# A change to a kernel

A Trainium2 kernel in raw Bass. Each change is traced through the code before it is run; then its result is given, and at the end why.

## The inputs

The reference program's inputs, by name, type and shape:

~~~text
x: float32 [64, 32, 512]
ctx_1024: float32 [64, 257, 512]
mask_Bx1x1xS2_fk0: float32 [64, 1, 1, 257]
L0_xattn_Wq: float32 [512, 512]
L0_xattn_bq: float32 [512]
L0_xattn_Wk: float32 [512, 512]
L0_xattn_bk: float32 [512]
L0_xattn_Wv: float32 [512, 512]
L0_xattn_bv: float32 [512]
L0_xattn_Wo: float32 [512, 512]
L0_xattn_bo: float32 [512]
L0_attn_in_proj_w: float32 [512, 2048]
L0_attn_conv_w: float32 [1024, 1, 4]
L0_attn_conv_b: float32 [1024]
L0_attn_x_proj_w: float32 [1024, 33]
L0_attn_dt_w: float32 [1024]
L0_attn_dt_b: float32 [1024]
L0_attn_A_log: float32 [1024, 16]
L0_attn_D: float32 [1024]
L0_attn_out_proj_w: float32 [1024, 512]
L0_ffn_w1: float32 [2048, 512]
L0_ffn_b1: float32 [2048]
L0_ffn_w2: float32 [512, 2048]
L0_ffn_b2: float32 [512]
~~~

## The kernel

This version passes the check below. Parts that the changes do not touch are left out, as marked.

~~~python
from contextlib import ExitStack
import concourse.bass as bass
import numpy as np
from concourse import mybir
P = 128
ALU = mybir.AluOpType
ACT = mybir.ActivationFunctionType
AX = mybir.AxisListType
F32 = mybir.dt.float32
BF16 = mybir.dt.bfloat16
RMAX = bass.bass_isa.ReduceOp.max
B, S, D = 64, 32, 512
# ... lines 13 to 32 left out
def perceiver_kernel(nc, x, ctx_kv, mask, Wq, bq, Wk, bk, Wv, bv, Wo, bo, Win, conv_w, conv_b, Wx,
# ... lines 34 to 44 left out
    with ExitStack() as ctx:
        def sem(name):
            return ctx.enter_context(nc.semaphore(name))
# ... lines 48 to 68 left out
        bqkv = sb("bqkv", [P, 3, DC])
        convw = sb("convw", [P, IC, TAPS])
        chan = sb("chan", [P, 4, IC])
        A_sb = sb("A_sb", [P, IC, NS])
        consts = sb("consts", [P, 4])
        x1 = sb("x1", [P, D])
        xn2T = sb("xn2T", [P, DC, P])
        xn3T = sb("xn3T", [P, DC, P])
        before_mamba = taken[0]
        xs = sb("xs", [P, IC, P])
        zs = sb("zs", [P, IC, P])
        dt = sb("dt", [P, IC, P])
        u = sb("u", [P, IC, P])
        bcd = sb("bcd", [2 * NS + 1, P])
        before_rows = taken[0]
        BC = sb("BC", [P, 2 * NS + 1, P])
        x2 = sb("x2", [P, D])
        xpad_flat = sb("xpad", [P, IC * BT * (S + TAPS - 1)])
        xD = sb("xD", [P, IC, P])
        stats = sb("stats", [P, 3, 12])
        ln_out = sb("ln_out", [P, 3, D])
        before_attention = taken[0]
        ctx_sb = sb("ctx_sb", [P, 2, D])
        ctxT = sb("ctxT", [P, DC, KF])
        lastT = sb("lastT", [P, DC, B])
        KT = sb("KT", [P, DC, KEYS + 1])
        V = sb("V", [P, 2, D])
        maskb = sb("maskb", [P, KEYS])
        maskn = sb("maskn", [P, KEYS])
        Pr = sb("Pr", [P, DC, KEYS])
        PT = sb("PT", [P, 2, DC, P])
        Q = sb("Q", [P, HC, P])
        oT = sb("oT", [P, DC, P])
        soft = sb("soft", [P, 3, DC])
        x_sb = sb("x_sb", [P, D])
        xbo = sb("xbo", [P, D])
        xnT = sb("xnT", [P, DC, P])
        sb("apart", [P, 800])
        dA = sb("dA", [P, 2, NS * BT, S])
        hb = sb("hb", [P, NS, P])
        xpad = xpad_flat[:].rearrange("p (e s) -> p e s", s=S + TAPS - 1)
        soft_tmp = xpad_flat[:, 0:IC * P].rearrange("p (c q) -> p c q", q=P)
        last_vT = ln_out[:, 2, 0:DC * B].rearrange("p (m b) -> p m b", b=B)
        bias_rows = ln_out[0:B, 1, :]
        hb_words = hb[:].rearrange("p n q -> p (n q)").bitcast(BF16)
        first.close()
        staging = ExitStack()
        WORDS = 4 * IC * P
        staging.enter_context(nc.sbuf_tensor("under", [P, before_mamba // 4], F32))
        wstage = [staging.enter_context(nc.sbuf_tensor("wstage0", [P, WORDS], F32))]
        staging.enter_context(nc.sbuf_tensor("between", [P, (before_rows - before_mamba) // 4 - WORDS], F32))
        wstage.append(staging.enter_context(nc.sbuf_tensor("wstage1", [P, WORDS], F32)))
        staging.close()
        second = ExitStack()
        def sc(name, shape, dt=F32):
            return second.enter_context(nc.sbuf_tensor(name, shape, dt))
        h_sb = sc("h_sb", [P, FC, NT * P])
        spacer = before_attention + 256 - 4 * FC * NT * P
        sc("spacer", [P, spacer // 4])
        w1qT = sc("w1qT", [P, DC, FF], BF16)
        w2qT = sc("w2qT", [P, FC, D], BF16)
        second.close()
        third = ExitStack()
        def sd(name, shape, dt=F32):
            return third.enter_context(nc.sbuf_tensor(name, shape, dt))
        sd("below", [P, FC * NT * P + spacer // 4 + FC * D])
        xblk = sd("xblk", [P, DC, TB])
        hq = sd("hq", [P, 2, FC, P], BF16)
        xq = sd("xq", [P, NT * P // TB, DC, TB], BF16)
        fmx = sd("fmx", [P, NT * FC // 4])
        third.close()
        w1q = h_sb[:, 2:4, :].rearrange("p a b -> p (a b)").bitcast(BF16).rearrange("p (i d) -> p i d", d=D)
        w2q = h_sb[:, 0:2, :].rearrange("p a b -> p (a b)").bitcast(BF16).rearrange("p (j f) -> p j f", f=FF)
        tail = w1qT[:, :, :].rearrange("p a b -> p (a b)").bitcast(F32).rearrange("p (n d) -> p n d", d=D)
        srow, brow = tail[:, 0, :], tail[:, 1, :]
        x2r, orow = tail[:, 2:6, :], tail[:, 6:8, :]
        kv_loaded = sem("kv_loaded")
        early_loaded = sem("early_loaded")
        w_loaded = sem("w_loaded")
        setup_own = sem("setup_own")
# ... lines 149 to 154 stand in the diff
        setup_act = sem("setup_act")
        last_rows = sem("last_rows")
        lastT_psum = sem("lastT_psum")
        lastT_copied = sem("lastT_copied")
        last_psum = sem("last_psum")
        last_vT_ready = sem("last_vT_ready")
        wo_loaded = sem("wo_loaded")
        bias_psum = sem("bias_psum")
        bias_ready = sem("bias_ready")
        bias_stored = sem("bias_stored")
        bias_loaded = sem("bias_loaded")
        ctx_loaded = sem("ctx_loaded")
        mask_loaded = sem("mask_loaded")
        mask_scaled = sem("mask_scaled")
        ctxT_psum = sem("ctxT_psum")
        ctxT_copied = sem("ctxT_copied")
        k_psum = sem("k_psum")
        k_copied = sem("k_copied")
        v_psum = sem("v_psum")
        v_copied = sem("v_copied")
        x1_part = sem("x1_part")
        qk_psum = sem("qk_psum")
        scored = sem("scored")
        exp_done = sem("exp_done")
        recip_done = sem("recip_done")
        p_ready = sem("p_ready")
        pt_psum = sem("pt_psum")
        pt_copied = sem("pt_copied")
        pt1_copied = sem("pt1_copied")
        o_psum = sem("o_psum")
        o_copied = sem("o_copied")
        wo_psum = sem("wo_psum")
        x1_ready = sem("x1_ready")
        x_loaded = sem("x_loaded")
        xbo_ready = sem("xbo_ready")
        xnT_psum = sem("xnT_psum")
        xnT_copied = sem("xnT_copied")
        q_psum = sem("q_psum")
        q_ready = sem("q_ready")
        ln_stat = [sem(f"ln_stat{i}") for i in range(3)]
        ln_rstd = [sem(f"ln_rstd{i}") for i in range(3)]
        ln_done = [sem(f"ln_done{i}") for i in range(3)]
        xn2T_psum = sem("xn2T_psum")
        xn2T_copied = sem("xn2T_copied")
        in_psum = sem("in_psum")
        xpad_ready = sem("xpad_ready")
        xpad_zeroed = sem("xpad_zeroed")
        zs_ready = sem("zs_ready")
        tap_done = sem("tap_done")
        conv_done = sem("conv_done")
        xs_ready = sem("xs_ready")
        bcd_psum = sem("bcd_psum")
        bcd_copied = sem("bcd_copied")
        bcd_stored = sem("bcd_stored")
        dtrow_loaded = sem("dtrow_loaded")
        bc_loaded = [sem("b_loaded"), sem("c_loaded")]
        dt_step = sem("dt_step")
        dt_act = sem("dt_act")
        u_ready = sem("u_ready")
        dA_ready = sem("dA_ready")
        scan_step = sem("scan_step")
        sum_step = sem("sum_step")
        xsD_ready = sem("xsD_ready")
        y_step = sem("y_step")
        y_ready = sem("y_ready")
        out_psum = sem("out_psum")
        x2_ready = sem("x2_ready")
        x1_kept = sem("x1_kept")
        x2_stored = sem("x2_stored")
        max_step = sem("max_step")
        xn3T_psum = sem("xn3T_psum")
        xn3T_copied = sem("xn3T_copied")
        xn3_stored = sem("xn3_stored")
        wf_loaded = [sem(f"wf_loaded{i}") for i in range(4)]
        w_max = sem("w_max")
        w_scaled = sem("w_scaled")
        w_quantised = sem("w_quantised")
        wq_stored = [sem(f"wq_stored{i}") for i in range(4)]
        wq_loaded = [sem("w1q_loaded"), sem("w2q_loaded")]
        fstep = sem("fstep")
        fpool = sem("fpool")
        sw2_stored = sem("sw2_stored")
        sw2_loaded = sem("sw2_loaded")
        wT_psum = sem("wT_psum")
        wT_copied = sem("wT_copied")
        xb_loaded = sem("xb_loaded")
        xq_step = sem("xq_step")
        h_psum = sem("h_psum")
        h_ready = sem("h_ready")
        h_maxed = sem("h_maxed")
        hr_step = sem("hr_step")
        hq_ready = sem("hq_ready")
        y_psum = sem("y_psum")
        row_step = sem("row_step")
        row_prep = sem("row_prep")
        xb_ready = sem("xb_ready")
        b1_loaded = sem("b1_loaded")
        f_scaled = sem("f_scaled")
        fmax_step = sem("fmax_step")
        o_ready = sem("o_ready")
        x2_loaded = [sem(f"x2_loaded{q}") for q in range(4)]
        out_stored = [sem("out_stored0"), sem("out_stored1")]
        block = ctx.enter_context(nc.Block())
        FINISH = {(0, "a"): range(14, 15), (0, "b"): range(15, 17), (0, "c"): range(17, 21), (0, "e"): range(21, 22),
                  (1, "a"): range(22, 23), (1, "b"): range(23, 25), (1, "c"): range(25, 27), (1, "d"): range(27, 28),
                  (2, "a"): range(28, 29), (2, "b"): range(29, 31), (2, "c"): range(31, 32)}
        BEGIN = {(2, "w"): range(0, 1), (2, "d"): range(1, 2), (2, "e"): range(2, 4), (3, "a"): range(4, 5),
                 (3, "b"): range(5, 7), (3, "c"): range(7, 9), (3, "d"): range(9, 11), (3, "e"): range(11, 14)}
        FINISH_DECAYS = {(0, "t"): ((5, 0), (5, 1)), (0, "w"): ((6, 0),), (1, "m"): ((6, 1),),
                         (1, "w"): ((7, 0),), (1, "d"): ((7, 1),)}
        BEGIN_DECAYS = {(2, "p"): ((0, 0), (0, 1)), (2, "w"): ((1, 0), (1, 1)), (3, "m"): ((2, 0),), (3, "p"): ((2, 1),),
                        (3, "w"): ((3, 0), (3, 1)), (3, "e"): ((4, 0), (4, 1))}
        def schedule(part, engine):
            part.load_context(0)
            part.kv_transpose(0, 0)
            part.load_context(1)
            part.kv_values(0, 0)
            part.kv_values(0, 1)
            part.kv_keys(0, None, None, None, None, False)
            part.keys_copy(0, 0)
            part.keys_copy(0, 1)
            part.load_x(0)
            part.ln_q(0)
            part.ln_q_rows(0)
            part.q_transpose(0)
            part.q_product(0)
            part.q_spread(0)
            def interval(ta, tm, to, more):
                here, front, back = ta is not None, tm is not None, to is not None
                for b in range(BT):
                    following = here and (b < BT - 1 or more)
                    g = ta * BT + b if here else None
                    keys = DC * (g + 2) if following else 0
                    def place(name):
                        if back:
                            part.decays(to, FINISH_DECAYS.get((b, name), ()))
                            part.scans(to, FINISH.get((b, name), ()))
                        if front:
                            part.decays(tm, BEGIN_DECAYS.get((b, name), ()))
                            part.scans(tm, BEGIN.get((b, name), ()))
                        if not front and not back:
                            part.weights_prepare(b, name)
                    if b == 0 and front:
                        part.x1_write(tm)
                    if b == 0 and here:
                        part.load_bias(ta)
                        part.residual(ta)
                    if here:
                        part.scores(g, ta, b, to)
                    if following:
                        part.kv_transpose(g + 1, ta + 2 if b == BT - 1 else 0)
                        if not isinstance(g, int) or g + 2 < B:
                            part.load_context(g + 2)
                    if b == 0 and here and more:
                        part.load_x(ta + 1)
                    if b == 0 and front:
                        part.mamba_norm(tm)
                        if not here:
                            part.weights_load()
                    if b == 1 and here and more:
                        part.ln_q(ta + 1)
                    place("a")
                    if here:
                        part.softmax(g)
                    place("m")
                    if b == 0 and front:
                        part.mamba_rows(tm)
                    if b == 2 and front:
                        part.rows_load(tm, 0)
                        part.mamba_steps(tm)
                    if b == 2 and here and more:
                        part.ln_q_rows(ta + 1)
                    if b == 3 and back:
                        part.out_rows(to)
                    if b == 3 and here and more:
                        part.q_product(ta + 1)
                        part.q_spread(ta + 1)
                    if following:
                        part.kv_keys(g + 1, b, ta, tm, to, more)
                        part.keys_copy(g + 1, 0)
                    if here:
                        part.normalise(g)
                    if following:
                        part.keys_copy(g + 1, 1)
                    place("k")
                    if b == 0 and front:
                        part.mamba_transpose(tm, keys)
                        part.mamba_in(tm, keys)
                    place("t")
                    if b == 0 and front:
                        part.mamba_pad(tm)
                        if not here:
                            part.weights_transpose(0)
                    if b == 2 and front:
                        part.mamba_softplus(tm)
                        part.mamba_gate(tm, keys)
                    place("b")
                    if here:
                        part.transpose_p(g)
                    if b == 0 and front:
                        part.mamba_taps(tm)
                    if b == 1 and front:
                        part.mamba_silu(tm)
                        if not here:
                            part.weights_transpose(1)
                    place("p")
                    if b == 2 and front:
                        part.rows_load(tm, 1)
                    if following:
                        part.kv_values(g + 1, 0)
                    place("c")
                    if b == 0 and front:
                        part.mamba_conv(tm)
                    if b == 2 and back:
                        part.mamba_gated(to)
                    if b == 2 and front:
                        part.mamba_dt(tm)
                    if here:
                        part.weigh_values(g, ta, b)
                    if b == 2 and here and not front:
                        part.bias_table()
                    place("w")
                    if b == 2 and front:
                        part.mamba_skip(tm)
                    if b == 2 and back:
                        part.mamba_out(to)
                    if following:
                        part.kv_values(g + 1, 1)
                    if b == 2 and here and more:
                        part.q_transpose(ta + 1)
                    if b == 2 and front:
                        part.gate_silu(tm)
                    place("d")
                    if b == 1 and front:
                        part.mamba_bcd(tm, keys)
                    if b == 2 and back:
                        part.out_sum(to)
                        part.out_norm(to)
                    place("e")
                    if b == 3 and front:
                        part.mamba_keep(tm)
                    if b == 3 and back:
                        part.out_transpose(to, keys)
                    if b == 3 and here:
                        part.wo_product(ta, keys)
            interval(0, None, None, True)
            interval(1, 0, None, True)
            interval(2, 1, 0, True)
            with engine.Fori(3, NT - 1) as t:
                interval(t, t - 1, t - 2, True)
            interval(NT - 1, NT - 2, NT - 3, False)
            interval(None, NT - 1, NT - 2, False)
            part.ffn_prefetch()
            interval(None, None, NT - 1, False)
        class Part:
            def load_context(self, g): pass
            def weights_prepare(self, b, name): pass
            def weights_load(self): pass
            def weights_transpose(self, i): pass
            def kv_transpose(self, g, rows): pass
            def kv_keys(self, g, b, ta, tm, to, more): pass
            def keys_copy(self, g, j): pass
            def kv_values(self, g, h): pass
            def load_x(self, t): pass
            def ln_q(self, t): pass
            def ln_q_rows(self, t): pass
            def q_transpose(self, t): pass
            def q_product(self, t): pass
            def q_spread(self, t): pass
            def residual(self, t): pass
            def load_bias(self, t): pass
            def bias_table(self): pass
            def scores(self, g, t, b, to): pass
            def softmax(self, g): pass
            def normalise(self, g): pass
            def transpose_p(self, g): pass
            def weigh_values(self, g, t, b): pass
            def wo_product(self, t, keys): pass
            def x1_write(self, t): pass
            def mamba_norm(self, t): pass
            def mamba_rows(self, t): pass
            def mamba_transpose(self, t, keys): pass
            def mamba_in(self, t, keys): pass
            def mamba_pad(self, t): pass
            def mamba_taps(self, t): pass
            def mamba_conv(self, t): pass
            def mamba_silu(self, t): pass
            def mamba_gate(self, t, keys): pass
            def gate_silu(self, t): pass
            def mamba_bcd(self, t, keys): pass
            def rows_load(self, t, i): pass
            def mamba_keep(self, t): pass
            def mamba_steps(self, t): pass
            def mamba_softplus(self, t): pass
            def mamba_dt(self, t): pass
            def mamba_skip(self, t): pass
            def decays(self, t, halves): pass
            def scans(self, t, steps): pass
            def mamba_gated(self, t): pass
            def mamba_out(self, t): pass
            def out_sum(self, t): pass
            def out_norm(self, t): pass
            def out_rows(self, t): pass
            def out_transpose(self, t, keys): pass
            def ffn_prefetch(self): pass
        def tile_rows(t):
            return bass.ds(t * P, P)
# ... lines 462 to 478 left out
        def apart(engine):
            engine.sem_inc(passed, 1)
        KV_DMAS, EARLY_DMAS, OTHER_DMAS = 13, 3, 8
        @block.sync
        def _(sp):
# ... lines 484 to 495 left out
            class Loads(Part):
# ... lines 497 to 524 left out
                def mamba_bcd(self, t, keys):
# ... lines 526 to 531 left out
                    apart(sp)
                    wait(sp, dt_step, 10 * t)
                    sp.dma_start(BC[:, 2 * NS, :], bcd_dram[2 * NS].partition_broadcast(P)).then_inc(dtrow_loaded, 16)
                def rows_load(self, t, i):
                    if not (isinstance(t, int) and t == 0):
                        sp.wait_ge(scan_step, 4 * IC * t - 3 + 2 * i)
                    apart(sp)
                    sp.dma_start(BC[:, NS * i:NS * (i + 1), :], bcd_dram[NS * i:NS * (i + 1)].partition_broadcast(P)
                                 ).then_inc(bc_loaded[i], 16)
                def out_sum(self, t):
                    sp.wait_ge(x2_ready, t + 1)
                    apart(sp)
                    sp.dma_start(x2_dram[tile_rows(t), :], x2[:]).then_inc(x2_stored, 16)
                def out_transpose(self, t, keys):
                    sp.wait_ge(xn3T_copied, t + 1)
                    apart(sp)
# ... lines 548 to 617 left out
        def _(pe):
# ... lines 619 to 631 left out
            class Products(Part):
# ... lines 633 to 642 left out
                def kv_keys(self, g, b, ta, tm, to, more):
                    wait(pe, k_copied, DC * g)
                    for j in range(2):
# ... lines 646 to 649 left out
                        if b == 1 and tm is not None:
                            pe.wait_ge(xpad_ready, 2 * tm + j + 1)
                        if b == 2 and j == 0 and tm is not None:
                            pe.wait_ge(bcd_copied, tm + 1)
                        if b == 3 and tm is not None:
                            pe.wait_ge(zs_ready, 2 * tm + j + 1)
# ... lines 656 to 671 left out
                def scores(self, g, t, b, to):
# ... lines 673 to 682 left out
                    apart(pe)
# ... lines 684 to 690 left out
                def transpose_p(self, g):
                    for h in range(2):
                        for m in range(DC):
                            pe.wait_ge(p_ready, DC * g + m + 1)
                            last = pe.transpose(bank[2 + h][:, m * P:(m + 1) * P], Pr[:, m, h * P:(h + 1) * P], idf[:])
                        last.then_inc(pt_psum, 1)
                def weigh_values(self, g, t, b):
# ... lines 698 to 704 left out
                    last.then_inc(o_psum, 1)
# ... lines 706 to 818 left out
        def _(act):
# ... lines 820 to 823 left out
            class Functions(Part):
# ... lines 825 to 845 left out
                def kv_values(self, g, h):
                    wait(act, o_psum, g)
# ... lines 848 to 869 left out
                def mamba_rows(self, t):
                    if isinstance(t, int) and t == 0:
                        act.wait_ge(bias_stored, 16)
                    self.layernorm_rows(1, t, x1[:], xn2T_psum)
# ... lines 874 to 886 left out
                def weigh_values(self, g, t, b):
                    act.wait_ge(o_psum, g + 1)
# ... lines 889 to 895 left out
                def transpose_p(self, g):
                    act.wait_ge(pt_psum, 2 * g + 1)
                    act.copy(PT[:, 0].rearrange("p m q -> p (m q)"), bank[2][:]).then_inc(pt_copied, 1)
                    act.wait_ge(pt_psum, 2 * g + 2)
                    act.copy(PT[:, 1].rearrange("p m q -> p (m q)"), bank[3][:]).then_inc(pt1_copied, 1)
# ... lines 901 to 942 left out
                    act.activation(soft_tmp, soft_tmp, ACT.Exp, scale=-1.0).then_inc(dt_act, 1)
                    act.wait_ge(dt_act, 4 * t + 2)
                    for half in (slice(0, IC // 2), slice(IC // 2, IC)):
                        act.activation(soft_tmp[:, half, :], soft_tmp[:, half, :], ACT.Ln, bias=1.0).then_inc(dt_act, 1)
                def mamba_skip(self, t):
                    wait(act, y_ready, t)
                    act.wait_ge(xs_ready, t + 1)
                    for c in range(IC):
                        last = act.mul(xD[:, c, :], xs[:, c, :], chan[:, 3, c:c + 1])
                    last.then_inc(xsD_ready, 1)
                def decays(self, t, halves):
                    first = isinstance(t, int) and t == 0
                    for c, half in halves:
                        if half == 0:
                            act.wait_ge(dt_step, 10 * t + (9 if c < IC // 2 else 10))
                            if c >= 2:
                                act.wait_ge(scan_step, 4 * IC * t + 4 * (c - 2) + 2)
                            elif not first:
                                act.wait_ge(scan_step, 4 * IC * t - 6 + 4 * c)
                        for n in range(NS // 2 * half, NS // 2 * (half + 1)):
                            last = act.activation(
                                dA[:, c % 2, n * BT:(n + 1) * BT, 1:],
                                dt[:, c, :].rearrange("p (b s) -> p b s", s=S)[:, :, 1:],
                                ACT.Exp, scale=A_sb[:, c, n:n + 1])
                        if half == 1:
                            last.then_inc(dA_ready, 1)
                def out_transpose(self, t, keys):
                    act.wait_ge(xn3T_psum, t + 1)
                    if not (isinstance(t, int) and t == 0):
                        act.wait_ge(xn3_stored, 16 * t)
                    act.copy(xn3T[:].rearrange("p c q -> p (c q)"), bank[6][:]).then_inc(xn3T_copied, 1)
            schedule(Functions(), act)
            act.wait_ge(x2_ready, NT)
            act.sem_inc(h_ready, 8)
            act.wait_ge(f_scaled, 1)
            act.wait_ge(x2_stored, 16 * NT)
            act.wait_ge(xn3_stored, 16 * NT)
            with act.Fori(0, NT * P // TB) as i:
                for f in range(FC):
                    act.wait_ge(h_psum, FC * i + f + 1)
                    act.activation(h_sb[:, f, bass.ds(i * TB, TB)], bank[f % 8][:], ACT.Relu,
                                   scale=fs[:, 5, f:f + 1], bias=fs[:, 7, f:f + 1]).then_inc(h_ready, 1)
            act.wait_ge(f_scaled, 2)
            act.wait_ge(h_ready, 8 + FC * (NT * P // TB))
            with act.Fori(0, NT // 2) as i:
                for r in range(2):
                    blk = h_sb[:, :, tile_rows(2 * i + r)]
                    act.activation(blk, blk, ACT.Identity, scale=fg[:, 6:7], bias=fg[:, 7:8]).then_inc(hr_step, 1)
        @block.gpsimd
        def _(pool):
            pool.memset(consts[:, 0:1], -0.5).then_inc(setup_pool, 1)
            pool.memset(dA[:], 0.0).then_inc(setup_pool, 1)
            pool.wait_ge(setup_pool, 1)
            def rstd(i, t):
                pool.wait_ge(ln_stat[i], 2 * (t + 1))
                wait(pool, ln_done[i], t)
                apart(pool)
                pool.tensor_scalar(stats[:, i, 8:9], stats[:, i, 7:8], LN_EPS, None, ALU.add).then_inc(ln_rstd[i], 1)
                pool.wait_ge(ln_rstd[i], 3 * t + 1)
                pool.tensor_tensor(stats[:, i, 9:10], stats[:, i, 8:9], consts[:, 0:1], ALU.pow).then_inc(ln_rstd[i], 1)
                pool.wait_ge(ln_rstd[i], 3 * t + 2)
                apart(pool)
                pool.tensor_scalar(stats[:, i, 10:11], stats[:, i, 6:7], stats[:, i, 9:10], -1.0, ALU.mult, ALU.mult
                                   ).then_inc(ln_rstd[i], 1)
            class Side(Part):
                def kv_keys(self, g, b, ta, tm, to, more):
                    wait(pool, scored, DC * g)
                    pool.wait_ge(mask_loaded, 16 * (g + 1))
                    apart(pool)
                    pool.tensor_scalar(maskn[:], maskb[:], -NEG, 1.0, ALU.mult, ALU.mult).then_inc(mask_scaled, 1)
                def ln_q(self, t):
                    rstd(0, t)
                def residual(self, t):
                    pool.wait_ge(x_loaded, 16 * (t + 1))
                    wait(pool, x1_ready, t)
                    if isinstance(t, int) and t == 0:
                        pool.tensor_copy(xbo[:], x_sb[:]).then_inc(xbo_ready, 1)
                    else:
                        pool.wait_ge(bias_loaded, 16 * BT * (t + 1))
                        apart(pool)
# ... lines 1023 to 1028 stand in the diff
                    pool.memset(xpad[:, :, 0:TAPS - 1], 0.0).then_inc(xpad_zeroed, 1)
# ... lines 1030 to 1036 stand in the diff
                                       ALU.mult, ALU.add).then_inc(max_step, 1)
                def mamba_keep(self, t):
                    wait(pool, x2_stored, 16 * t)
                    wait(pool, ln_done[2], t)
                    pool.wait_ge(x1_ready, t + 1)
                    apart(pool)
                    pool.tensor_copy(x2[:], x1[:]).then_inc(x1_kept, 1)
            schedule(Side(), pool)
            pool.wait_ge(max_step, 2 * NT)
            pool.partition_all_reduce(fg[:, 0:1], xmax[:, 0:1], P, RMAX).then_inc(fpool, 1)
            pool.wait_ge(fmax_step, 1)
            pool.partition_all_reduce(fg[:, 4:5], fg[:, 3:4], P, RMAX).then_inc(fpool, 1)
            pool.wait_ge(row_prep, 5)
            with pool.Fori(0, NT // 4) as i:
                for q in range(4):
                    pool.wait_ge(x2_loaded[q], 16 * (i + 1))
                    pool.tensor_tensor(x2r[:, q, :], x2r[:, q, :], brow, ALU.add).then_inc(xb_ready, 1)
        @block.vector
        def _(dve):
            dve.memset(xmax[:, 0:1], LOWEST).then_inc(setup_own, 1)
            dve.wait_ge(lastT_psum, 1)
            dve.tensor_copy(hb[:, 0:DC, 0:B], bank[0][:, 0:DC * B].rearrange("p (c b) -> p c b", b=B)
                            ).then_inc(lastT_copied, 1)
            dve.tensor_scalar(lastT[:], bank[0][:, 0:DC * B].rearrange("p (c b) -> p c b", b=B), -1.0, None, ALU.mult
                              ).then_inc(lastT_negated, 1)
            dve.wait_ge(kv_loaded, 16 * KV_DMAS)
            dve.tensor_copy(KT[:, :, KF:KEYS], bqkv[:, 1, :].unsqueeze(2)).then_inc(kcol_ready, 1)
            dve.wait_ge(last_psum, 1)
            dve.tensor_tensor(last_vT, bank[2][:, 0:DC * B].rearrange("p (m b) -> p m b", b=B),
                              bqkv[:, 2, :].unsqueeze(2).broadcast_to([P, DC, B]), ALU.add).then_inc(last_vT_ready, 1)
            def layernorm_statistics(i, t, rows):
                dve.bn_stats(stats[:, i, 0:6], rows).then_inc(ln_stat[i], 1)
                wait(dve, ln_rstd[i], 3 * t)
                dve.wait_ge(ln_stat[i], 2 * t + 1)
                apart(dve)
                dve.bn_aggr(stats[:, i, 6:8], stats[:, i, 0:6]).then_inc(ln_stat[i], 1)
            steps = [0]
            def step(instruction):
                steps[0] += 1
                instruction.then_inc(fstep, 1)
                dve.wait_ge(fstep, steps[0])
            class Elementwise(Part):
                def weights_prepare(self, b, name):
                    if name == "c":
                        self.weights_max(b)
                    if name == "d":
                        self.weights_scale(b)
                    if name == "e":
                        self.weights_round(b, 0)
                    if name == "a" and b > 0:
                        self.weights_round(b - 1, 1)
                    if name == "e" and b == BT - 1:
                        self.weights_round(b, 1)
                def weights_max(self, i):
                    row, n = (1, FC // 2) if i < 2 else (3, DC // 2)
                    cols = slice(n * (i % 2), n * (i % 2 + 1))
                    dve.wait_ge(wf_loaded[i], 16)
                    dve.tensor_reduce(fs[:, row, cols], weight_rows(wstage[i % 2][:], i), AX.X, ALU.max,
                                      apply_absolute_value=True).then_inc(w_max, 1)
                def weights_scale(self, i):
                    row, n = (1, FC // 2) if i < 2 else (3, DC // 2)
                    cols = slice(n * (i % 2), n * (i % 2 + 1))
                    dve.wait_ge(w_max, i + 1)
                    step(dve.tensor_scalar(fs[:, row, cols], fs[:, row, cols], Q_EPS, 1.0 / 127.0, ALU.max, ALU.mult))
                    step(dve.reciprocal(fs[:, row + 1, cols], fs[:, row, cols]))
                    rows = weight_rows(wstage[i % 2][:], i)
                    for k in range(n):
                        at = n * (i % 2) + k
                        dve.tensor_scalar(rows[:, k, :], rows[:, k, :], fs[:, row + 1, at:at + 1], ROUND,
                                          ALU.mult, ALU.add).then_inc(w_scaled, 1)
                def weights_round(self, i, half):
                    if half == 0:
                        dve.wait_ge(w_scaled, (FC // 2, FC, FC + DC // 2, FC + DC)[i])
                        if i > 0:
                            dve.wait_ge(wq_stored[i - 1], 16)
                        else:
                            dve.wait_ge(last_psum, 1)
                    part = slice(WORDS // 2 * half, WORDS // 2 * (half + 1))
                    dve.tensor_scalar(hb_words[:, part], wstage[i % 2][:, part], ROUND, 127.0,
                                      ALU.subtract, ALU.min).then_inc(w_quantised, 1)
# ... lines 1117 to 1130 left out
                def score_pass(self, g, m):
                    dve.wait_ge(qk_psum, DC * g + m + 1)
                    apart(dve)
                    dve.tensor_tensor_reduce(Pr[:, m, :], bank[2 + m][:, 0:KEYS], maskn[:], 1.0, HIGHEST,
                                             ALU.add, ALU.min, soft[:, 0, m:m + 1]).then_inc(scored, 1)
                def scores(self, g, t, b, to):
                    wait(dve, pt_psum, 2 * g)
                    dve.wait_ge(mask_scaled, g + 1)
                    apart(dve)
# ... lines 1140 to 1144 left out
                def x1_write(self, t):
# ... lines 1146 to 1149 left out
                    if isinstance(t, int) and t == 0:
                        dve.tensor_tensor(x1[:], bank[7][:], xbo[:], ALU.add).then_inc(x1_part, 1)
                        dve.wait_ge(x1_part, 1)
                        dve.wait_ge(bias_loaded, 16 * BT)
                        dve.tensor_tensor(x1[:], x1[:], bo_sb[:], ALU.add).then_inc(x1_ready, 1)
                    else:
                        dve.tensor_tensor(x1[:], bank[7][:], xbo[:], ALU.add).then_inc(x1_ready, 1)
                def bias_table(self):
                    dve.wait_ge(bias_psum, 1)
                    dve.wait_ge(early_loaded, 16 * EARLY_DMAS)
                    dve.tensor_tensor(bias_rows, bank[5][0:B, :], bo_sb[0:B, :], ALU.add).then_inc(bias_ready, 1)
# ... lines 1161 to 1166 left out
                def mamba_conv(self, t):
                    dve.wait_ge(xpad_zeroed, t + 1)
                    for half in range(2):
                        for k in range(1, TAPS):
                            for c in range(4 * half, 4 * half + 4):
# ... lines 1172 to 1178 left out
                                dve.scalar_tensor_tensor(acc, src, tap, acc, ALU.mult, ALU.add).then_inc(conv_done, 1)
                def mamba_steps(self, t):
                    dve.wait_ge(dtrow_loaded, 16 * (t + 1))
                    wait(dve, dA_ready, IC * t)
                    for c in range(IC):
                        dve.tensor_scalar(dt[:, c, :], BC[:, 2 * NS, :], chan[:, 1, c:c + 1], chan[:, 2, c:c + 1],
                                          ALU.mult, ALU.add).then_inc(dt_step, 1)
                def mamba_dt(self, t):
                    for i, half in enumerate((slice(0, IC // 2), slice(IC // 2, IC))):
                        dve.wait_ge(dt_act, 4 * t + 3 + i)
                        dve.scalar_tensor_tensor(dt[:, half, :], dt[:, half, :], 0.0, soft_tmp[:, half, :],
                                                 ALU.max, ALU.add).then_inc(dt_step, 1)
# ... lines 1191 to 1194 left out
                def scans(self, t, steps):
                    flat = hb[:].rearrange("p n q -> p (n q)")
                    for k in steps:
# ... lines 1198 to 1208 left out
                        elif k % 4 == 1:
                            dve.wait_ge(dA_ready, IC * t + c + 1)
                            ins = dve.tensor_tensor_scan(flat, dA[:, c % 2].rearrange("p n s -> p (n s)"), flat, 0.0,
                                                         ALU.mult, ALU.add)
# ... lines 1213 to 1216 left out
                        else:
                            n = NS // 2
                            for level in range(3):
                                if level:
                                    dve.wait_ge(sum_step, 3 * (IC * t + c) + level)
                                dve.tensor_tensor(hb[:, 0:n, :], hb[:, 0:n, :], hb[:, n:2 * n, :], ALU.add
# ... lines 1223 to 1225 left out
                            ins = dve.tensor_tensor(u[:, c, :], hb[:, 0, :], hb[:, 1, :], ALU.add)
                        ins.then_inc(scan_step, 1)
                def mamba_gated(self, t):
                    dve.wait_ge(scan_step, 4 * IC * (t + 1))
                    dve.wait_ge(xsD_ready, t + 1)
                    dve.tensor_tensor(u[:], u[:], xD[:], ALU.add).then_inc(y_step, 1)
# ... lines 1232 to 1234 left out
                def out_sum(self, t):
# ... lines 1236 to 1238 left out
                    apart(dve)
                    dve.tensor_tensor_reduce(x2[:], bank[5][:], x2[:], 1.0, LOWEST, ALU.add, ALU.max,
# ... lines 1241 to 1256 left out
            step(dve.tensor_scalar(fs[:, 7, :], fs[:, 7, :], ROUND, ROUND, ALU.add, ALU.subtract))
            dve.tensor_tensor(fs[:, 7, :], fs[:, 7, :], fs[:, 5, :], ALU.mult).then_inc(f_scaled, 1)
            def quantise_block(i):
                dve.wait_ge(xb_loaded, 16 * (i + 1))
                dve.tensor_scalar(xblk[:], xblk[:], fg[:, 2:3], ROUND, ALU.mult, ALU.add).then_inc(xq_step, 1)
# ... lines 1262 to 1286 left out
            def result_rows(j, q, stored):
# ... lines 1288 to 1293 left out
                dve.tensor_tensor(orow[:, r, :], orow[:, r, :], x2r[:, q, :], ALU.add).then_inc(o_ready, 1)
# ... lines 1295 to 1303 left out
            dve.tensor_scalar(brow, brow, ROUND, ROUND, ALU.add, ALU.subtract).then_inc(row_prep, 1)
# ... lines 1305 to 1338 left out
~~~

## The check

Each version is built for the chip and then run in the instruction-level simulator with its race detector on. The run must end, and the outputs must be finite and agree with the reference within bounds. A version can fail by a data race, a semaphore race, a deadlock, NaN or inf, wrong values, a read of memory that it has not written, or a refusal by the build. The simulator fills memory that was never written with NaN and refuses most reads of bytes that still belong to an earlier tile. The race detector takes semaphore waits and drains, with what follows from them, as order. Queue order serves between TensorE's matmuls and transposes, except in the row-tile case below; on another engine it does not order a compute instruction's write after an earlier compute instruction's read, whatever the distance. It also counts as data races, when nothing orders them, two engines on one PSUM bank and 32-partition quadrant, reads included; two matmuls from different row tiles of one tiling mode into one bank and quadrant; and two Pool instructions in which different Q7 cores both read or both write the same 16 partitions, the cores being counted from each operand's start partition. A wait on an engine's compute instruction covers its earlier compute instructions. Most reads of SBUF or PSUM bytes last written under another tensor's name are refused, padding included.

## Change 1, to the kernel above

~~~diff
--- before.py
+++ after.py
@@ -149,6 +149,7 @@
         wk_grouped = sem("wk_grouped")
         wq_scaled = sem("wq_scaled")
         passed = sem("passed")
+        acc_t = sem("acc_t")
         lastT_negated = sem("lastT_negated")
         kcol_ready = sem("kcol_ready")
         setup_pool = sem("setup_pool")
@@ -1023,6 +1024,9 @@
                         pool.tensor_tensor(xbo[:], x_sb[:], bo_sb[:], ALU.add).then_inc(xbo_ready, 1)
                 def mamba_norm(self, t):
                     rstd(1, t)
+                    pool.wait_ge(o_psum, 4 * t + 1)
+                    apart(pool)
+                    pool.dma_start(xbo[:, 0:256], xbo[:, 256:512], accum_op=ALU.add).then_inc(acc_t, 16)
                 def mamba_pad(self, t):
                     wait(pool, dt_step, 10 * t)
                     apart(pool)
@@ -1030,7 +1034,6 @@
                 def out_norm(self, t):
                     rstd(2, t)
                     pool.wait_ge(ln_rstd[2], 3 * t + 3)
-                    apart(pool)
                     wait(pool, max_step, 2 * t)
                     apart(pool)
                     pool.tensor_scalar(xmax[:, 1:2], stats[:, 2, 11:12], stats[:, 2, 9:10], stats[:, 2, 10:11],
~~~

### Trace

1. Diff, in order.
 - It adds a semaphore `acc_t`.
 - In `mamba_norm`, after `rstd(1, t)`, Pool gains `pool.wait_ge(o_psum, 4 * t + 1)`, an `apart(pool)`, and an accumulating DMA from `xbo[:, 256:512]` into `xbo[:, 0:256]` that increments `acc_t` by 16.
 - In Pool's `out_norm`, one `apart(pool)` between two waits goes.

2. The name `acc_t` appears in its declaration and on the DMA's `.then_inc(acc_t, 16)`. The diff adds no wait on it, and the code before the change did not have the name, so the left-out lines cannot wait on it either. The printed semaphores are under the 256 on the core, of which some are reserved, so one more likely fits.

3. Is the operand legal? The DMA is issued from `pool`, and the Trainium skill's DMA page ties accumulate-in-flight to the GpSimd queue. Both sides are F32 in SBUF. Source columns 256 to 511 and destination columns 0 to 255 do not overlap, inside `[P, D]` with D = 512. No element is named twice. Nothing printed gives a ground for refusal.

4. Can the new wait hang? PE gives `o_psum` one increment per g, in `weigh_values`, so four per tile. In `interval(1, 0, None, True)`, t is 0 and the wait is for 1, met by g = 0 in the interval before. With t = 2 in `interval(3, ...)` it is for 9, and g = 8 belongs to tile 2, already in the previous interval. At t = NT - 1 = 15 it is for 61, met by g = 60. PE is the only printed incrementer, so no deadlock and no ambiguous wait arises.

5. Who holds `xbo` when the DMA runs? In `interval(1, 0, ...)` at b = 0, Pool's schedule is `residual(1)` first, then `mamba_norm(0)`. `residual(1)` waits `x1_ready` for 1, adds `x_sb` and `bo_sb` into `xbo`, and increments `xbo_ready` to 2. So the DMA meets tile 1's residual, not tile 0's leftovers.

6. Is the DMA ordered after that Pool write? `rstd(1, 0)` follows, with `pool.wait_ge(ln_rstd[1], 1)` and `pool.wait_ge(ln_rstd[1], 2)` on later Pool instructions. A wait on an engine's compute instruction covers its earlier compute instructions, so the `xbo` write is complete. The older DVE read in `x1_write(0)` is covered by `wait(pool, x1_ready, 1)`. The front side is closed.

7. What follows on `xbo`? In `interval(2, 1, 0, True)`, DVE runs `x1_write(1)`: `dve.tensor_tensor(x1[:], bank[7][:], xbo[:], ALU.add)`. Its waits are in left-out lines 1146 to 1149. Whatever they are, none names `acc_t`. A wait on `xbo_ready` would cover `residual(1)`, issued before the DMA. A wait on a later Pool compute instruction would not cover the DMA's data either, since a DMA's landing is shown by its full completion count. So the DMA's write of columns 0 to 255 and DVE's read of the whole row have no order between them.

8. Does a later DMA or the loop give order? This happens in `interval(2, ...)`, before `engine.Fori(3, NT - 1)`, so no loop edge stands between. The next writer, `residual(2)`, waits `x1_ready` for 2, which comes from DVE's reading instruction and does not depend on the DMA. Its write of `xbo` is therefore also unordered with the DMA's read and write. A middle trip, t = 8, repeats the pair: the DMA of `mamba_norm(7)` against `x1_write(8)` and `residual(9)`. Consecutive accumulates into the same columns are unordered too. The final DMA, `mamba_norm(15)`, has no later printed access.

9. Values: if the DMA lands early, tile 1's `xbo` left half holds left plus right half, and x1 is wrong by a residual-sized amount. That is a second fault, seen at the final comparison only.

10. The removed `apart(pool)` increments `passed`, on which no printed line waits. The neighbours `pool.wait_ge(ln_rstd[2], 3 * t + 3)` and `wait(pool, max_step, 2 * t)` remain, with an `apart(pool)` before the `tensor_scalar`. The reads of `stats` columns 9 and 10 stay covered, and two waits in a row already stand in `rstd`. Nothing is lost there.

11. Weighing: the missing wait on `acc_t` leaves the DMA unordered with DVE's read in `x1_write(1)` and Pool's write in `residual(2)` on every schedule. The race detector should meet that in the third interval, well before outputs are compared. Wrong values rank second. The forecast is a data race on `xbo`.

Verdict before the run: it fails with a data race (chance of passing: 2 in 100).

### Result

The version failed with a data race.

~~~text
RaceCondition: Single-core race (core 0)
READ(xbo) without proper synchronization with prior op WRITE(xbo) that updates acc_t to 16, but this READ only waited on acc_t >= 0. The prior op is SDMA packets on SWDGE queue 0 (qPoolDynamic) engines 0,1,2,3,4,5,6,7,8,9,10,11,12,13,14,15 (#0 on engine 0).
Prior Instruction I-6005 :  PL DMACopy out=[dt.float32@xbo_set:[[512, 128], [1, 256]]] in=[dt.float32@xbo_set+256:[[512, 128], [1, 256]]] queue=qPoolDynamic mode=Copy oob_is_err=True cce_op=AluOpType.add single_packet=False ant_dge_precooked=False  update:S[acc_t]+=16
Current Instruction I-6740 : DVE TensorTensor wait:S[ln_done1]>=1 out=[dt.float32@x1_set:[[512, 128], [1, 512]]] in=[dt.float32@bank7_set:[[512, 128], [1, 512]], dt.float32@xbo_set:[[512, 128], [1, 512]]] op=AluOpType.add  update:S[x1_ready]++1
~~~

## Trying a fix

Step 7 holds: I-6005 is the DMA of `mamba_norm(0)`, I-6740 the read in `x1_write(1)`, with `acc_t` >= 0 known where 16 is needed. Given step 9, a wait alone leaves wrong values; the accumulate must run and land between that tile's read and the next `residual` write.

~~~diff
--- before.py
+++ after.py
@@ -1020,4 +1020,8 @@
                         pool.tensor_copy(xbo[:], x_sb[:]).then_inc(xbo_ready, 1)
                     else:
+                        pool.wait_ge(o_psum, 4 * t - 3)
+                        apart(pool)
+                        pool.dma_start(xbo[:, 0:256], xbo[:, 256:512], accum_op=ALU.add).then_inc(acc_t, 16)
+                        pool.wait_ge(acc_t, 16 * t)
                         pool.wait_ge(bias_loaded, 16 * BT * (t + 1))
                         apart(pool)
@@ -1025,7 +1029,4 @@
                 def mamba_norm(self, t):
                     rstd(1, t)
-                    pool.wait_ge(o_psum, 4 * t + 1)
-                    apart(pool)
-                    pool.dma_start(xbo[:, 0:256], xbo[:, 256:512], accum_op=ALU.add).then_inc(acc_t, 16)
                 def mamba_pad(self, t):
                     wait(pool, dt_step, 10 * t)
~~~

In `residual(t)`, `x1_ready` >= t puts the DMA after DVE's last read, and `acc_t` >= 16 * t puts its landing before the full rewrite of `xbo`, so no sum reaches x1. Residuals 1 to 15 issue one DMA each, so the counts match; the final tile's DMA, which had no successor, drops out. The `o_psum` wait was met in the previous interval. The earlier `xbo` write is ordered before the DMA by Pool's own `ln_rstd[0]` waits in `rstd(0, t)`, issued after it. Chance of passing: 89 in 100.

The patched version passed the check.

The pass confirms that the moved DMA, with `pool.wait_ge(acc_t, 16 * t)` before the rewrite, raises no reported race and leaves the outputs within bounds; it was not run on a chip. This cures the fault. Given up are the final tile's DMA, so 15 are issued instead of 16, and the overlap of each DMA with later Pool work. Each sum is now overwritten by the `residual` that waits for it, so no printed line uses the DMA's result. That the final DMA "had no successor" goes by the name `xbo` only: by the printed sizes its bytes probably lie under `xblk` of the later `third` layout (`HC` is not printed), and no wait on `acc_t` would have held a later write there behind the DMA. The order of the earlier `xbo` write follows from Pool's own printed `ln_rstd[0]` waits in `rstd(0, t)`.

## Why change 1 failed

The rule comes from the message and from the Trainium skill's DMA page: DMA data has landed only when the full completion count has arrived. A wait on Pool's compute instructions does not give that. Before the change Pool's `residual` was the only printed writer of `xbo`, and its `wait(pool, x1_ready, t)` kept each rewrite behind DVE's read.

A chip would be harmed too (not run). The accumulate adds the right half into the left half of tile 1's residual. A DVE read after it takes wrong values, and an overlapping one may take a mixture.

The trace in hindsight. The forecast before the failing run was right. Step 7 decided it, by naming the DMA of `mamba_norm(0)` against the read in `x1_write(1)`; steps 5 and 6 set it up by placing `residual(1)` before the DMA. Step 7 touched the left-out waits of `x1_write` but rested only on `acc_t` having no waiter, and the message's "acc_t >= 0" confirms that. Recounted, the waits of step 4 are 1, 9 and 61 for t = 0, 2 and 15. The end of step 8 likewise goes by the name `xbo` only and misses the probable reuse of its bytes by `xblk`. The result settles the legality question of step 3, since the kernel was built, and shows that the run got past the first `o_psum` wait. The clash with `residual(2)`, the unordered accumulates of successive tiles and the wrong values of step 9 were not seen as failures. The patched version still accumulates, but issues each DMA after DVE's last read of the row and waits for its landing before `residual` rewrites the row, so it has none of them.

To carry over. When a change adds a DMA on a buffer that other engines use, look for a wait on its full completion count, on the next user's engine or on one that this user is ordered behind, before the next read or write of its destination and the next write of its source; a semaphore that is only incremented orders nothing. Check also that the DMA's result is wanted by the next reader, since a wait alone does not mend values.
